# A change to a kernel

A Trainium2 kernel in raw Bass. Each change is traced through the code before it is run; then its result is given, and at the end why.

## The inputs

The reference program's inputs, by name, type and shape:

~~~text
x: float32 [4, 512, 512]
fside_BxS2xS2_0: float32 [4, 512, 512]
ctx_1024: float32 [4, 512, 256]
L0_attn_in_proj_weight: float32 [2048, 512]
L0_attn_conv1d_weight: float32 [1024, 1, 4]
L0_attn_x_proj_weight: float32 [160, 1024]
L0_attn_dt_proj_weight: float32 [1024, 128]
L0_attn_dt_proj_bias: float32 [1024]
L0_attn_A_log: float32 [1024, 16]
L0_attn_D: float32 [1024]
L0_attn_out_proj_weight: float32 [512, 1024]
L0_ffn_gate_w: float32 [16, 512]
L0_ffn_w1: float32 [16, 128, 512]
L0_ffn_w2: float32 [16, 512, 128]
L0_ffn_w3: float32 [16, 128, 512]
L0_ffn_ws_gate: float32 [512, 512]
L0_ffn_ws_up: float32 [512, 512]
L0_ffn_ws_down: float32 [512, 512]
L0_ffn_shared_gate_w: float32 [1, 512]
~~~

## The kernel

This version passes the check below. Parts that the changes do not touch are left out, as marked.

~~~python
from contextlib import ExitStack
import numpy as np
import concourse.bass as bass
from concourse import mybir
F32 = mybir.dt.float32
BF16 = mybir.dt.bfloat16
U32 = mybir.dt.uint32
ALU = mybir.AluOpType
ACT = mybir.ActivationFunctionType
AX = mybir.AxisListType
P = 128
B = 4
T = 512
D = 512
DI = 1024
NS = 16
# ... lines 17 to 21 left out
TT = T // P
KD = D // P
NBLK = DI // P
STEPS = 2
BLK_Q = NBLK // STEPS
EXP_Q = (NE + NSH) // STEPS
CN = 2
CHUNKS = NS // CN
CH_Q = BLK_Q * CHUNKS
W_RING = 4
SLOTS_E = 2
SHARED_Q = NSH // STEPS
EW = 2 * D + D
EPS_LN = 1e-5
# ... lines 36 to 41 stand in the diff
ITEMS = ([("xi", m) for m in range(8)] + [("z", 0), ("z", 1), ("bc", 0), ("dt", 0), ("z", 2), ("z", 3)]
         + [("dl", j) for j in range(8)] + [("z", m) for m in range(4, 8)])
W_ITEMS = [it for it in ITEMS if it[0] in ("xi", "z")]
W_USES = len(W_ITEMS) + NBLK
PHASES = [("g", 0), ("u", 0)]
for _i in range(1, EXP_Q):
    PHASES += [("g", _i), ("u", _i), ("d", _i - 1)]
PHASES += [("d", EXP_Q - 1)]
MLP = [("stats0", 0), ("norm0", 1), ("reduce0", 3), ("diag0", 4), ("scales0", 6), ("integers0", 8),
       ("transposed0", 10), ("h", 11), ("act", 12), ("reduce1", 13), ("diag1", 14), ("scales1", 15),
# ... lines 52 to 57 stand in the diff
def build(nc, x, w_in, conv_w, xp_w, dt_w, dt_b, a_log, d_skip, out_w, gu_w, gu_wT, dn_w, dn_wT, gate_w,
          exp_w, out):
    with ExitStack() as ctx:
        def sb(name, shape, dt=F32):
            return ctx.enter_context(nc.sbuf_tensor(name, shape, dt))
        def sem(name):
            return ctx.enter_context(nc.semaphore(name))
        bc_dram = nc.dram_tensor("bc_dram", (2 * NS, T), F32, kind="Internal").ap()
        comb_dram = nc.dram_tensor("comb_dram", (NE + 1, T), F32, kind="Internal").ap()
        ident = sb("ident", [P, P])
# ... lines 68 to 80 left out
        wst = sb("wst", [P, W_RING, 512])
        ew = sb("ew", [P, SLOTS_E, EW])
        comb_bc = sb("comb_bc", [P, SLOTS_E, T])
        x2 = sb("x2", [P, TT, D])
# ... lines 85 to 88 left out
        BB = sb("BB", [P, NS, T])
        CB = sb("CB", [P, NS, T])
        du = sb("du", [P, 1, T])
        work = sb("work", [P, 6144])
        pairs = sb("pairs", [P, 4, T])
# ... lines 94 to 103 left out
        dBu = work[:, 2048:6144].rearrange("p (s n t) -> p s n t", s=4, n=CN)
        xpad = work[:, 0:1030].rearrange("p (s t) -> p s t", s=2)
        xT = work[:, 2048:4096].rearrange("p (k t) -> p k t", k=KD)
        xn = work[:, 4096:6144].rearrange("p (k t) -> p k t", k=TT)
# ... lines 108 to 110 left out
        guwT = BB[:, 0:4, :]
        guw = CB[:, 0:4, :]
# ... lines 113 to 117 left out
        dnw = CB[:, 8:10, :].rearrange("p a (b i) -> p (a b) i", b=2)
        dnwT = CB[:, 10:12, :]
# ... lines 120 to 134 left out
        bank = [ctx.enter_context(nc.psum_tensor(f"bank{i}", [P, 512], F32)) for i in range(8)]
        acc = bank[0:4]
        accb = [t[:, :].bitcast(BF16) for t in acc]
        G, U = bank[4], bank[5]
        Y = [bank[6], bank[7]]
# ... lines 140 to 146 stand in the diff
            "ex_ready comb_ready comb_ps cT_ready comb_out init linkA linkAN linkLN linkX linkG linkO linkS linkSP sp_e_ready relu_ready sp_inv_ready sp_err_ready sum_ready").split()}
        w_in_s = [sem(f"w_in{i}") for i in range(W_RING)]
        ew_up = [sem(f"ew_up{i}") for i in range(SLOTS_E)]
        ew_down = [sem(f"ew_down{i}") for i in range(SLOTS_E)]
        bcast = [sem(f"bcast{i}") for i in range(4)]
        def wait(eng, name, value):
            s = S[name] if isinstance(name, str) else name
            if not isinstance(value, int) or value > 0:
                eng.wait_ge(s, value)
        class Chain:
            def __init__(self, eng, name, base):
                self.eng, self.sem, self.base, self.n = eng, S[name], base, 0
            def mark(self, ins):
                self.n += 1
                ins.then_inc(self.sem, 1)
            def wait(self):
                self.eng.wait_ge(self.sem, self.base + self.n)
            def __call__(self, ins):
                self.mark(ins)
                self.wait()
# ... lines 167 to 175 left out
        def _(sp):
            for dst, src in ((cw, conv_w), (dtb, dt_b), (dsk, d_skip), (A_sb, a_log), (xpw, xp_w),
                             (dtw, dt_w), (gatew, gate_w)):
                sp.dma_start(dst[:], src).then_inc(S["const_in"], 16)
            def batch_x(b):
                return x[bass.ds(b, 1), :, :].rearrange("o (t p) d -> p (o t) d", p=P)
            def weight(b, n, src):
                m = n - W_RING
                if m < 0:
                    wait(sp, "o_used", NBLK * b + m + 1)
                elif m < len(W_ITEMS):
                    sp.wait_ge(S["a_ps"], len(ITEMS) * b + ITEMS.index(W_ITEMS[m]) + 1)
# ... lines 188 to 201 stand in the diff
                        sp.wait_ge(S["bc_out"], 16 * b + 16)
                        wait(sp, "q_ready", 4 * TT * (b - 1) + 2 * TT)
                        broadcast(b, 0)
                wait(sp, "lin_ps", 2 * TT * b)
                broadcast(b, 1)
                wait(sp, "tr_done", 2 * b)
                broadcast(b, 2)
                if not isinstance(b, int):
                    comb_rows(b - 1)
                    sp.wait_ge(S["comb_out"], 16 * b)
                broadcast(b, 3)
            def broadcast(b, g):
                for half, dst in enumerate((BB, CB)):
                    rows = bc_dram[half * NS + 4 * g:half * NS + 4 * g + 4, :]
                    sp.dma_start(dst[:, 4 * g:4 * g + 4, :],
                                 rows.rearrange("n t -> (n t)").partition_broadcast(P)
                                 .rearrange("p (n t) -> p n t", n=4)).then_inc(bcast[g], 16)
            def load_e(be, jj):
                qe = STEPS * be + jj
                sp.wait_ge(S["comb_out"], 16 * be + 16)
                for i in range(EXP_Q):
                    routed = EXP_Q - SHARED_Q
                    e = jj * routed + i if i < routed else NE + jj * SHARED_Q + (i - routed)
                    src = exp_w[bass.ds(e, 1), :, :].rearrange("o p n -> p (o n)")
                    sp.wait_ge(S["u_done"], EXP_Q * qe + i + 1)
                    sp.dma_start(ew[:, i % SLOTS_E, 0:2 * D], src[:, 0:2 * D]).then_inc(ew_up[i % SLOTS_E], 16)
                    sp.wait_ge(S["down_done"], EXP_Q * qe + i + 1)
                    sp.dma_start(ew[:, i % SLOTS_E, 2 * D:3 * D], src[:, 2 * D:3 * D]).then_inc(ew_down[i % SLOTS_E], 16)
# ... lines 230 to 263 stand in the diff
            nc.gpsimd.memset(ones[:], 1.0)
            nc.gpsimd.memset(zerob[:], 0.0)
            nc.gpsimd.memset(magic[:], MAGIC)
# ... lines 267 to 269 left out
            nc.gpsimd.affine_select(out=ident[:], in_=ident[:], compare_op=ALU.not_equal, fill=1.0, base=0,
                                    pattern=[[-1, P]], channel_multiplier=1).then_inc(S["ident_done"], 1)
            pool.wait_ge(S["ident_done"], 2)
            nc.gpsimd.tensor_copy(identb[:], ident[:]).then_inc(S["const_done"], 1)
            nc.gpsimd.iota(iota[:], pattern=[[1, NE]], base=0, channel_multiplier=0,
                           allow_small_or_imprecise_dtypes=True).then_inc(S["const_done"], 1)
            def power(ready, value, dst, src, exponent, done):
                pool.wait_ge(S[ready], value)
                nc.gpsimd.tensor_tensor(dst, src, exponent, ALU.pow).then_inc(S[done], 1)
            def norm(l):
                power("var_ready", l + 1, rstd[:], mv[:, :, 1], halfpow[:, 1, :], "rstd_ready")
            def mlp_step(b, k):
                if k == "stats0":
                    norm(2 * b)
                elif k in ("reduce0", "reduce1"):
# ... lines 285 to 287 left out
                elif k == "sum":
                    norm(2 * b + 1)
            def stage_a(b, mlp):
                power("a_var_ready", b + 1, a_rstd, a_mv[:, :, 1], halfpow[:, 1, :], "a_rstd_ready")
                for n, (kind, m) in enumerate(ITEMS):
                    if kind == "dl":
                        softplus(b, m)
                    if mlp:
                        mlp_steps(mlp_step, b - 1, n, 0)
            def step(b, jj, scan, experts):
                q = STEPS * b + jj
                qe = STEPS * (b - 1) + jj
                if scan:
# ... lines 301 to 303 left out
                def chunk(c):
                    jl, s, n0 = c // CHUNKS, c % 4, CN * (c % CHUNKS)
                    if c % CHUNKS == 0:
                        dj = delta[:, bass.ds(jj * BLK_Q + jl, 1), :].rearrange("p o t -> p (o t)")
                        uj = u[:, bass.ds(jj * BLK_Q + jl, 1), :].rearrange("p o t -> p (o t)")
                        pool.wait_ge(S["dbu_ready"], ONE + CH_Q * q + c)
                        nc.gpsimd.tensor_tensor(du[:, 0, :], dj, uj, ALU.mult).then_inc(S["du_ready"], 1)
                        pool.wait_ge(S["du_ready"], BLK_Q * q + jl + 1)
                    pool.wait_ge(bcast[n0 // 4], 32 * (b + 1))
                    pool.wait_ge(S["hs_ready"], CREDIT + CH_Q * q + c - 3)
                    nc.gpsimd.tensor_tensor(
                        dBu[:, s, :, :], du[:, 0:1, :].broadcast_to([P, CN, T]),
                        BB[:, n0:n0 + CN, :], ALU.mult).then_inc(S["dbu_ready"], 1)
                def gate(i):
                    pool.wait_ge(S["t2_done"], ONE + EXP_Q * qe + i + 1)
                    pool.wait_ge(S["down_done"], EXP_Q * qe + i + 1)
# ... lines 320 to 329 stand in the diff
                nc.gpsimd.tensor_tensor(delta[:, m, :], delta[:, m, :], sp_ln[m % 2], ALU.add
                                        ).then_inc(S["sum_ready"], 1)
                pool.wait_ge(S["sum_ready"], NBLK * b + m + 1)
# ... lines 333 to 335 left out
            stage_a(0, False)
            with pool.Fori(0, STEPS) as jj:
                step(0, jj, True, False)
            with pool.Fori(1, B) as b:
                stage_a(b, True)
                with pool.Fori(0, STEPS) as jj:
                    step(b, jj, True, True)
            whole_mlp(mlp_step, B - 1)
            with pool.Fori(0, STEPS) as jj:
                step(B, jj, False, True)
        @block.scalar
# ... lines 347 to 356 stand in the diff
                    if r >= 2:
                        sc.wait_ge(S["u_ready"], NBLK * b + r - 1)
                    nc.scalar.activation(etm[:, r % 2, :], u[:, m, :], ACT.Tanh).then_inc(S["th_ready"], 1)
                for n, (kind, m) in enumerate(ITEMS):
                    sc.wait_ge(S["a_ps"], len(ITEMS) * b + n + 1)
                    ps = bank[4 + n % 4]
                    if kind == "xi":
                        if m >= 2:
                            sc.wait_ge(S["conv_done"], NBLK * b + m - 1)
# ... lines 366 to 368 left out
                    elif kind == "z":
                        if m == 0:
                            tanh_x(NBLK - 1)
                            sc.wait_ge(S["u_ready"], NBLK * b + NBLK - 1)
                        elif m == 1:
                            sc.wait_ge(S["u_ready"], NBLK * b + NBLK)
                        else:
                            sc.wait_ge(S["z_ready"], NBLK * b + m - 1)
                        nc.scalar.activation(etm[:, m % 2, :], ps[:, :], ACT.Tanh, scale=0.5
                                             ).then_inc(S["th_ready"], 1)
                    elif kind == "bc":
                        nc.scalar.copy(bcS, ps[0:2 * NS, :]).then_inc(S["bc_ready"], 1)
                    elif kind == "dt":
                        nc.scalar.copy(dtT, ps[:, :]).then_inc(S["dt_ready"], 1)
                    else:
                        s = m % 2
                        if m < 2:
                            sc.wait_ge(S["conv_done"], NBLK * (b + 1))
                        else:
                            sc.wait_ge(S["delta_ready"], NBLK * b + m - 1)
                        nc.scalar.activation(sp_e[s], ps[:, :], ACT.Abs, bias=dtb[:, m:m + 1]
                                             ).then_inc(S["linkSP"], 1)
                        sc.wait_ge(S["linkSP"], 2 * (NBLK * b + m) + 1)
                        nc.scalar.activation(sp_e[s], sp_e[s], ACT.Exp, scale=-1.0).then_inc(S["sp_e_ready"], 1)
                        sc.wait_ge(S["sp_e_ready"], NBLK * b + m + 1)
# ... lines 394 to 396 left out
                        sc.wait_ge(S["linkSP"], 2 * (NBLK * b + m) + 2)
# ... lines 398 to 401 left out
            def step(b, jj, scan, experts):
                q = STEPS * b + jj
                qe = STEPS * (b - 1) + jj
                if scan:
                    sc.wait_ge(S["delta_ready"], NBLK * (b + 1))
                def chunk(c):
                    jl, s, n0 = c // CHUNKS, c % 2, CN * (c % CHUNKS)
                    dj = delta[:, bass.ds(jj * BLK_Q + jl, 1), 1:T].rearrange("p o t -> p (o t)")
                    sc.wait_ge(S["scan_done"], 2 + CH_Q * q + c - 1)
# ... lines 411 to 413 left out
                    ins.then_inc(S["da_ready"], 1)
                def tanh_g(i):
                    sc.wait_ge(S["g_done"], EXP_Q * qe + i + 1)
                    sc.wait_ge(S["t1_done"], ONE + EXP_Q * qe + i)
                    nc.scalar.activation(etm[:, 0, :], G[:, :], ACT.Tanh, scale=0.5).then_inc(S["eth_ready"], 1)
                for p in range(CH_Q):
                    if scan:
                        chunk(p)
                    if experts and p >= 1 and p - 1 < len(PHASES) and PHASES[p - 1][0] == "g":
                        tanh_g(PHASES[p - 1][1])
            def magic_rows(b, layer, src_x, src_w):
                sc.wait_ge(S["rinv_ready"], 2 * b + layer + 1)
                for i in range(2 * TT):
                    src = (src_x if i < TT else src_w)[:, i % TT, :]
                    nc.scalar.activation(src, src, ACT.Identity, scale=rr[:, 2, i:i + 1], bias=magic[:, 0:1]
                                         ).then_inc(S["mg_ready"], 1)
            def weight_scales(b, layer):
                sc.wait_ge(S["wsc_ps"], 2 * b + layer + 1)
                nc.scalar.copy(wsc, acc[2][:, :]).then_inc(S["wsc_ready"], 1)
            def mlp_step(b, k):
                if k == "scales0":
                    magic_rows(b, 0, x1n, guw)
                elif k == "integers0":
                    weight_scales(b, 0)
                elif k == "h":
                    for t in range(TT):
                        sc.wait_ge(S["h_ready"], TT * b + t + 1)
                        nc.scalar.activation(hth[:, t, :], x1n[:, t, 0:INT], ACT.Tanh, scale=0.5
                                             ).then_inc(S["hth_ready"], 1)
                elif k == "scales1":
                    magic_rows(b, 1, act, dnw)
                elif k == "integers1":
                    weight_scales(b, 1)
                elif k == "x3":
                    sc.wait_ge(S["tr_done"], 2 * b + 2)
                    for i in range(KD):
                        nc.scalar.copy(x3T[:, i, :], acc[i][:, :]).then_inc(S["x3_ready"], 1)
                elif k == "logits":
                    sc.wait_ge(S["ex_arg"], b + 1)
                    nc.scalar.activation(pr[:, 0, :, :], pr[:, 0, :, :], ACT.Exp)
                    nc.scalar.activation(gm[:, 3, :], lg[:, :, NE], ACT.Exp, scale=-1.0).then_inc(S["ex_ready"], 1)
# ... lines 455 to 478 stand in the diff
            ve.wait_ge(S["a_exp"], 1)
            V.tensor_scalar(A_sb[:], A_sb[:], -1.0, None, ALU.mult).then_inc(S["init"], 1)
# ... lines 481 to 484 left out
            def norm_stats(l, src, st, mv, var_ready, link):
                for t in range(TT):
                    link.mark(V.bn_stats(st[:, t, :], src[:, t, :]))
                link.wait()
# ... lines 489 to 491 left out
                link.wait()
                V.tensor_scalar(mv[:, :, 1], mv[:, :, 1], EPS_LN, None, ALU.add).then_inc(S[var_ready], 1)
                assert link.n == LINKS["LN"], ("LN", link.n)
            def norm_apply(l, src, dst, mv, rstd, var_ready, rstd_ready, xn_ready):
                ve.wait_ge(S[rstd_ready], l + 1)
                ve.wait_ge(S[var_ready], l + 1)
# ... lines 498 to 504 stand in the diff
                norm_apply(b, xn, xn, a_mv, a_rstd, "a_var_ready", "a_rstd_ready", "a_xn_ready")
                link(V.memset(xpad[:, :, 0:TAPS - 1], 0.0))
# ... lines 507 to 512 stand in the diff
                    link(V.tensor_scalar(u[:, m, :], xp[:, 0:T], cw[:, m, 0:1], None, ALU.mult))
                    for j in range(1, TAPS):
                        ins = V.scalar_tensor_tensor(out=u[:, m, :], in0=xp[:, j:j + T], scalar=cw[:, m, j:j + 1],
                                                     in1=u[:, m, :], op0=ALU.mult, op1=ALU.add)
# ... lines 517 to 519 left out
                def silu_x(m):
                    ve.wait_ge(S["th_ready"], 2 * NBLK * b + m + 1)
                    V.scalar_tensor_tensor(out=u[:, m, :], in0=etm[:, m % 2, :], scalar=1.0, in1=u[:, m, :],
                                           op0=ALU.add, op1=ALU.mult).then_inc(S["u_ready"], 1)
                def silu_z(m, n):
                    ve.wait_ge(S["th_ready"], 2 * NBLK * b + NBLK + m + 1)
                    V.scalar_tensor_tensor(out=zg[:, m, :], in0=etm[:, m % 2, :], scalar=1.0,
                                           in1=bank[4 + n % 4][:, :], op0=ALU.add, op1=ALU.mult
                                           ).then_inc(S["z_ready"], 1)
                def softplus(m):
                    s = m % 2
                    ve.wait_ge(S["sp_e_ready"], NBLK * b + m + 1)
                    link(V.tensor_scalar(sp_err[s], sp_e[s], 1.0, -1.0, ALU.add, ALU.add))
# ... lines 533 to 535 left out
                for n, (kind, m) in enumerate(ITEMS):
# ... lines 537 to 540 left out
                    elif kind == "z":
# ... lines 542 to 544 left out
                    elif kind == "dl":
                        softplus(m)
                    if mlp:
# ... lines 548 to 550 left out
                assert link.n == LINKS["A"], ("A", link.n)
            def step(b, jj, scan, experts):
                q = STEPS * b + jj
                qe = STEPS * (b - 1) + jj
                if scan:
                    ve.wait_ge(S["linkA"], LINKS["A"] * (b + 1))
                def scan_chunk(c):
                    s = c % 4
                    ve.wait_ge(S["da_ready"], CH_Q * q + c + 1)
                    ve.wait_ge(S["dbu_ready"], ONE + CH_Q * q + c + 1)
                    state = dBu[:, s, :, :].rearrange("p n t -> p (n t)")
                    V.tensor_tensor_scan(state, dA[:, c % 2, :, :].rearrange("p n t -> p (n t)"), state,
                                         0.0, ALU.mult, ALU.add).then_inc(S["scan_done"], 1)
                def product(c):
                    s, n0 = c % 4, CN * (c % CHUNKS)
                    ve.wait_ge(S["scan_done"], 2 + CH_Q * q + c + 1)
                    ve.wait_ge(bcast[n0 // 4], 32 * (b + 1))
                    V.tensor_tensor(dBu[:, s, :, :], dBu[:, s, :, :], CB[:, n0:n0 + CN, :], ALU.mult
                                    ).then_inc(S["prod_done"], 1)
# ... lines 570 to 583 stand in the diff
                    V.scalar_tensor_tensor(out=zjl, in0=ujl, scalar=0.5, in1=zjl, op0=ALU.mult, op1=ALU.mult
                                           ).then_inc(S["y_done"], 1)
                def expert_gate(i):
                    ve.wait_ge(S["eth_ready"], EXP_Q * qe + i + 1)
                    ve.wait_ge(S["hm_ready"], ONE + EXP_Q * qe + i)
                    V.scalar_tensor_tensor(out=etm[:, 1, :], in0=etm[:, 0, :], scalar=1.0, in1=G[:, :],
                                           op0=ALU.add, op1=ALU.mult).then_inc(S["t1_done"], 1)
                def expert_up(i):
                    ve.wait_ge(S["u_done"], DOWN_CREDIT + EXP_Q * qe + i + 1)
                    ve.wait_ge(S["t1_done"], ONE + EXP_Q * qe + i + 1)
                    V.tensor_tensor(etm[:, 1, :], etm[:, 1, :], U[:, :], ALU.mult).then_inc(S["t2_done"], 1)
                for p in range(CH_Q + 1):
# ... lines 596 to 608 stand in the diff
                            expert_gate(PHASES[p - 2][1])
                        if 2 <= p < len(PHASES) + 2 and PHASES[p - 2][0] == "u":
                            expert_up(PHASES[p - 2][1])
            def finish(be):
                ve.wait_ge(S["moe_done"], be + 1)
                for t in range(TT):
                    V.tensor_tensor(x2[:, t, :], x2[:, t, :], acc[t][:, :], ALU.add).then_inc(S["fin_done"], 1)
            class Quant:
                def __init__(self, b, layer):
                    self.b, self.layer, self.r = b, layer, 2 * b + layer
                    self.x, self.w, self.wT = ((x1n, guw, guwT), (act, dnw, dnwT))[layer]
                    self.width = (D, INT)[layer]
                    self.kt = self.width // P
                def link(self, first):
                    before = sum(QUANT_LINKS[0]) if self.layer else 0
                    return Chain(ve, "linkX", sum(map(sum, QUANT_LINKS)) * self.b + before
                                 + sum(QUANT_LINKS[self.layer][:first]))
                def reduce(self):
# ... lines 627 to 638 left out
                    link.wait()
# ... lines 640 to 654 left out
                def scales(self):
                    link = self.link(2)
                    ve.wait_ge(S["sbc_ps"], self.r + 1)
                    for src, row, r0 in ((self.w, acc[0], TT), (self.x, acc[1], 0)):
                        for t in range(TT):
                            link.mark(V.tensor_tensor(src[:, t, :], src[:, t, :], row[:, 0:self.width], ALU.mult))
                        link.wait()
                        for t in range(TT):
                            link.mark(V.tensor_reduce(rr[:, 0, r0 + t:r0 + t + 1], src[:, t, :], AX.X, ALU.max,
                                                      apply_absolute_value=True))
                    link.wait()
                    link(V.tensor_scalar(rr[:, 1, :], rr[:, 0, :], EPS_Q, 1.0 / QMAX, ALU.max, ALU.mult))
                    V.reciprocal(rr[:, 2, :], rr[:, 1, :]).then_inc(S["rinv_ready"], 1)
                    for t in range(TT):
                        V.tensor_scalar(dg[:, t, :], ident[:], rr[:, 1, TT + t:TT + t + 1], None, ALU.mult
                                        ).then_inc(S["wdiag_ready"], 1)
                    assert link.n == QUANT_LINKS[self.layer][2], ("scales", link.n)
                def integers(self):
                    for i in range(2 * TT):
                        ve.wait_ge(S["mg_ready"], 2 * TT * self.r + i + 1)
                        src, o = (self.x if i < TT else self.w)[:, i % TT, :], (i % TT) * self.width
                        V.tensor_scalar(q_rows[i // TT][:, o:o + self.width], src, MAGIC, QMAX,
# ... lines 677 to 685 left out
                    ve.wait_ge(S["lin_ps"], TT * self.r + t + 1)
                    V.scalar_tensor_tensor(out=x1n[:, t, :], in0=acc[t][:, :], scalar=rr[:, 1, t:t + 1], in1=wsc,
                                           op0=ALU.mult, op1=ALU.mult).then_inc(S[ready], 1)
# ... lines 689 to 695 stand in the diff
                link_o = TT * 4 * b
                q = Quant(b, 1 if k.endswith("1") or k == "sum" else 0)
                if k == "stats0":
                    ve.wait_ge(S["linkO"], link_o + TT)
                    norm_stats(2 * b, x2, st, mv, "var_ready", Chain(ve, "linkLN", LINKS["LN"] * 2 * b))
                elif k in ("norm0", "norm1"):
                    norm_apply(2 * b + int(k[-1]), x2, x1n, mv, rstd, "var_ready", "rstd_ready", "xn_ready")
                elif k in ("reduce0", "reduce1"):
                    q.reduce()
                elif k in ("diag0", "diag1"):
                    q.diag()
                elif k in ("scales0", "scales1"):
                    q.scales()
                elif k in ("integers0", "integers1"):
                    q.integers()
                elif k in ("transposed0", "transposed1"):
                    q.transposed()
                elif k == "h":
# ... lines 714 to 716 left out
                elif k == "act":
                    for t in range(TT):
                        ve.wait_ge(S["hth_ready"], TT * b + t + 1)
                        V.scalar_tensor_tensor(out=act[:, t, :], in0=hth[:, t, :], scalar=1.0, in1=x1n[:, t, 0:INT],
                                               op0=ALU.add, op1=ALU.mult).then_inc(S["linkO"], 1)
# ... lines 722 to 725 left out
                elif k == "sum":
# ... lines 727 to 729 left out
                    for t in range(TT):
                        ve.wait_ge(S["linkO"], link_o + 2 * TT + t + 1)
                        V.tensor_tensor(x2[:, t, :], x2[:, t, :], x1n[:, t, :], ALU.add).then_inc(S["linkO"], 1)
# ... lines 733 to 740 left out
            def logits(b):
# ... lines 742 to 747 left out
                assert link.n == LINKS["G"][0], ("G0", link.n)
            def router(b):
                link = Chain(ve, "linkG", sum(LINKS["G"]) * b + LINKS["G"][0])
                ve.wait_ge(S["ex_ready"], b + 1)
                link(V.tensor_reduce(gm[:, 1, :], pr[:, 0, :, :], AX.X, ALU.add))
                link(V.reciprocal(gm[:, 2, :], gm[:, 1, :]))
                link.mark(V.tensor_tensor(pr[:, 0, :, :], pr[:, 0, :, :], rows(gm[:, 2, :]), ALU.mult))
                link.wait()
# ... lines 756 to 758 left out
                link.wait()
# ... lines 760 to 762 left out
                link.wait()
                link(V.tensor_copy(topf[:, 0, :, :], topi[:, :, 0:2]))
                link(V.tensor_tensor(gm[:, 4, :], top[:, :, 0], top[:, :, 1], ALU.add))
# ... lines 766 to 773 left out
                    link(V.tensor_tensor(pr[:, 1 + i, :, :], pr[:, 1 + i, :, :], rows(topf[:, 1, :, i]), ALU.mult))
                link(V.tensor_tensor(comb[:, :, 0:NE], pr[:, 1, :, :], pr[:, 2, :, :], ALU.add))
                link(V.tensor_scalar(gm[:, 3, :], gm[:, 3, :], 1.0, None, ALU.add))
# ... lines 777 to 792 stand in the diff
            finish(B - 1)
        @block.tensor
        def _(pe):
            mm = nc.tensor.matmul
            pe.wait_ge(S["const_in"], 16 * 7)
            pe.wait_ge(S["const_done"], 2)
            def norm_transposes(l, src, dst, xn_ready, done):
                for t in range(TT):
                    pe.wait_ge(S[xn_ready], TT * l + t + 1)
# ... lines 802 to 809 stand in the diff
                for kind, m in ITEMS:
                    freed.append({"xi": ("xpad_ready", NBLK * b + m + 1), "z": ("z_ready", NBLK * b + m + 1),
                                  "bc": ("bc_ready", b + 1), "dt": ("dt_ready", b + 1),
                                  "dl": ("relu_ready", NBLK * b + m + 1)}[kind])
                for n, (kind, m) in enumerate(ITEMS):
                    if mlp and n > 0:
                        mlp_steps(mlp_step, b - 1, n - 1, PE_BEHIND - 1)
                    ps = bank[4 + n % 4]
                    if n >= 4:
                        pe.wait_ge(S[freed[n - 4][0]], freed[n - 4][1])
                    if kind in ("xi", "z"):
                        pe.wait_ge(w_in_s[used % W_RING], 16 * (W_USES // W_RING * b + used // W_RING + 1))
                        for k in range(KD):
                            ins = mm(ps[:, :], wst[:, used % W_RING, k * P:(k + 1) * P], xT[:, k, :],
                                     start=(k == 0), stop=(k == KD - 1))
                        used += 1
                    elif kind == "bc":
                        pe.wait_ge(S["u_ready"], NBLK * (b + 1))
                        for k in range(NBLK):
                            ins = mm(ps[0:2 * NS, :], xpw[:, k, DTR:DTR + 2 * NS], u[:, k, :],
                                     start=(k == 0), stop=(k == NBLK - 1))
                    elif kind == "dt":
                        for k in range(NBLK):
                            ins = mm(ps[:, :], xpw[:, k, 0:DTR], u[:, k, :], start=(k == 0), stop=(k == NBLK - 1))
                    else:
                        pe.wait_ge(S["dt_ready"], b + 1)
                        ins = mm(ps[:, :], dtw[:, m * P:(m + 1) * P], dtT, start=True, stop=True)
                    ins.then_inc(S["a_ps"], 1)
                if mlp:
                    mlp_steps(mlp_step, b - 1, len(ITEMS) - 1, PE_BEHIND - 1)
                pe.wait_ge(S["z_ready"], NBLK * (b + 1))
            def step(b, jj, scan, experts):
                q = STEPS * b + jj
# ... lines 843 to 853 stand in the diff
                        pe.wait_ge(ew_up[sl], 16 * (EXP_Q // SLOTS_E * qe + i // SLOTS_E + 1))
                        pe.wait_ge(S["t1_done"], ONE + EXP_Q * qe + i)
                    if kind == "u":
                        pe.wait_ge(S["t2_done"], ONE + EXP_Q * qe + i)
                    if kind in "gu":
                        o = 0 if kind == "g" else D
                        for k in range(KD):
                            ins = mm((G if kind == "g" else U)[:, :], ew[:, sl, o + k * P:o + (k + 1) * P], x3T[:, k, :],
                                     start=(k == 0), stop=(k == KD - 1))
                        ins.then_inc(S["g_done" if kind == "g" else "u_done"], 1)
                    else:
                        pe.wait_ge(S["hm_ready"], ONE + EXP_Q * qe + i + 1)
                        pe.wait_ge(ew_down[sl], 32 * (EXP_Q // SLOTS_E * qe + i // SLOTS_E + 1))
                        for t in range(TT):
# ... lines 868 to 878 stand in the diff
                for t in range(TT):
                    mm(acc[t][:, :], zerob[:], zeros4,
                       start=True, stop=False, skip_group_check=True)
            def experts_end():
                for t in range(TT):
                    ins = mm(acc[t][:, :], zerob[:], zeros4, start=False, stop=True, skip_group_check=True)
                ins.then_inc(S["moe_done"], 1)
            zeros4 = zerob[:, 0:P].rearrange("p (o c) -> p o c", o=1).broadcast_to([P, 4, P])
            def mlp_step(b, k):
                layer = int(k[-1]) if k[-1] in "01" else 0
                r, kt = 2 * b + layer, (KD, 2)[layer]
                if k in ("norm0", "norm1"):
                    norm_transposes(2 * b + layer, x1n, acc, "xn_ready", "tr_done")
                elif k in ("diag0", "diag1"):
                    pe.wait_ge(S["diag_ready"], 2 * (KD + 2) * b + (2 * (KD + 2) if layer else 2 * KD))
                    for dst, d0 in ((acc[0], 0), (acc[1], 4)):
                        for i in range(kt):
                            ins = mm(dst[:, i * P:(i + 1) * P], ones[:], dg[:, d0 + i, :], start=True, stop=True)
                    ins.then_inc(S["sbc_ps"], 1)
                elif k in ("scales0", "scales1"):
                    pe.wait_ge(S["wdiag_ready"], TT * (r + 1))
                    for i in range(TT):
                        ins = mm(acc[2][:, i * P:(i + 1) * P], ones[:], dg[:, i, :], start=True, stop=True)
                    ins.then_inc(S["wsc_ps"], 1)
                elif k in ("integers0", "integers1"):
# ... lines 904 to 915 left out
                elif k in ("transposed0", "transposed1"):
                    pe.wait_ge(S["qT_ready"], 2 * r + 2)
                    for t in range(TT):
                        for f in range(kt):
                            ins = mm(acc[t][:, :], q_cols[0][:, f * T + t * P:f * T + (t + 1) * P],
                                     q_cols[1][:, f * T:(f + 1) * T], start=(f == 0), stop=(f == kt - 1))
                        ins.then_inc(S["lin_ps"], 1)
                elif k == "act":
                    for t in range(TT):
                        pe.wait_ge(S["a_ready"], TT * b + t + 1)
                        for f in range(INT // P):
                            ins = nc.tensor.transpose(acc[f][:, t * P:(t + 1) * P], act[:, t, f * P:(f + 1) * P],
                                                      ident[:])
                    ins.then_inc(S["xc_ps"], 1)
                elif k == "x3":
                    pe.wait_ge(S["x3_ready"], KD * (b + 1))
                    for t in range(TT):
                        for f in range(KD):
                            ins = mm(acc[0][:, t * (NE + 1):(t + 1) * (NE + 1)], x3T[:, f, t * P:(t + 1) * P],
                                     gatew[:, f, :], start=(f == 0), stop=(f == KD - 1))
                    ins.then_inc(S["lg_ps"], 1)
                elif k == "router":
                    pe.wait_ge(S["comb_ready"], b + 1)
# ... lines 939 to 965 stand in the diff
                step(B, jj, False, True)
            experts_end()
def kernel(**a):
# ... lines 969 to 985 left out
    arrays = {
# ... lines 987 to 995 left out
        "gu_w": np.stack([tiles(w) for w in gu]),
        "gu_wT": np.stack([cols(w) for w in gu]),
        "dn_w": np.stack([tiles(w) for w in dn]),
        "dn_wT": np.stack([cols(w) for w in dn]),
# ... lines 1000 to 1011 left out
~~~

## The check

Each version is built for the chip and then run in the instruction-level simulator with its race detector on. The run must end, and the outputs must be finite and agree with the reference within bounds. A version can fail by a data race, a semaphore race, a deadlock, NaN or inf, wrong values, a read of memory that it has not written, or a refusal by the build. The simulator fills memory that was never written with NaN and refuses most reads of bytes that still belong to an earlier tile.

## Change 1, to the kernel above

~~~diff
--- before.py
+++ after.py
@@ -36,6 +36,11 @@
 EPS_Q = 1e-6
 QMAX = 127.0
 MAGIC = 1.5 * 2.0 ** 23
+QUADS = CHUNKS // 2
+QUAD_Q = CH_Q // 2
+QUADS_V = 2
+QUADS_P = QUAD_Q - QUADS_V
+TWO = 2
 CREDIT = 4
 ONE = 1
 DOWN_CREDIT = SLOTS_E
@@ -52,6 +57,7 @@
        ("integers1", 16), ("transposed1", 18), ("sum", 19), ("norm1", 20), ("x3", 21), ("logits", 22),
        ("router", 24)]
 PE_BEHIND = 3
+NSUM_BEHIND = 2
 TH_ORDER = [("xi", m) for m in range(8)] + [("z", m) for m in range(8)]
 LINKS = {"A": 42, "LN": 8, "G": (2, 22)}
 QUANT_LINKS = ((4 + 4 + 2, 2, 17), (2 + 2 + 2, 2, 17))
@@ -140,7 +146,7 @@
         S = {n: sem(n) for n in (
             "const_in a_var_ready a_rstd_ready a_xn_ready a_tr_done zero_done ident_done const_done a_exp x_in x_res var_ready rstd_ready xn_ready tr_done xT_ready a_ps "
             "xpad_ready conv_done th_ready u_ready z_ready bc_ready bc_out dt_ready delta_ready "
-            "du_ready dbu_ready da_ready scan_done prod_done hs_ready nsum_done y_done "
+            "quad_ready quad_v_ready du_ready dbu_ready da_ready scan_done prod_done hs_ready nsum_done y_done "
             "g_done u_done eth_ready t1_done t2_done hm_ready down_done moe_done fin_done out_done "
             "o_used xw_in xc_ps s_arg s_pow diag_ready sbc_ps rinv_ready wdiag_ready mg_ready wsc_ps "
             "wsc_ready q_ready qT_ps qT_ready lin_ps h_ready hth_ready a_ready x3_ready lg_ps ex_arg "
@@ -188,14 +194,17 @@
                 else:
                     sp.wait_ge(S["o_used"], NBLK * b + m - len(W_ITEMS) + 1)
                 sp.dma_start(wst[:, n % W_RING, :], src).then_inc(w_in_s[n % W_RING], 16)
-            def load_a(b):
+            def load_x(b):
                 wait(sp, "hs_ready", 0 if isinstance(b, int) else CREDIT + STEPS * CH_Q * b)
                 sp.dma_start(xn, batch_x(b)).then_inc(S["x_in"], 16)
+            def load_a(b):
                 n = 0
                 for kind, m in ITEMS:
                     if kind in ("xi", "z"):
                         weight(b, n, w_in[m + (NBLK if kind == "z" else 0)])
                         n += 1
+                        if n == W_RING and not isinstance(b, int):
+                            load_mlp(b - 1)
                     if (kind, m) == ("z", 3):
                         sp.wait_ge(S["bc_ready"], 1 + b)
                         sp.dma_start(bc_dram, bcS).then_inc(S["bc_out"], 16)
@@ -230,34 +239,37 @@
                     src = comb_dram[bass.ds(e, 1), :] if i < routed else comb_dram[NE:NE + 1, :]
                     sp.dma_start(comb_bc[:, i % SLOTS_E, :], src.rearrange("o t -> (o t)").partition_broadcast(P)
                                  ).then_inc(ew_down[i % SLOTS_E], 16)
-            def load_o(b):
+            def load_res(b):
                 sp.wait_ge(S["prod_done"], STEPS * CH_Q * (b + 1))
                 sp.dma_start(x1n, batch_x(b)).then_inc(S["x_res"], 16)
-                for k in range(NBLK):
+            def load_o(b, ks):
+                for k in ks:
                     weight(b, len(W_ITEMS) + k, out_w[k])
-                for dst, src in ((guw, gu_w), (guwT, gu_wT), (dnw, dn_w), (dnwT, dn_wT)):
+            def load_mlp(b):
+                for dst, src in ((guwT, gu_wT), (guw, gu_w), (dnw, dn_w), (dnwT, dn_wT)):
                     sp.dma_start(dst, src[bass.ds(b, 1)].rearrange("o p k n -> p (o k) n")
                                  ).then_inc(S["xw_in"], 16)
-            def store(be):
-                sp.wait_ge(S["fin_done"], TT * be + TT)
-                sp.dma_start(out[bass.ds(be, 1), :, :].rearrange("o (t p) d -> p (o t) d", p=P), x2[:]
-                             ).then_inc(S["out_done"], 16)
             def comb_rows(b):
                 sp.wait_ge(S["cT_ready"], b + 1)
                 sp.dma_start(comb_dram, cT).then_inc(S["comb_out"], 16)
+            load_x(0)
             load_a(0)
-            load_o(0)
+            load_o(0, range(W_RING))
             with sp.Fori(1, B) as b:
+                load_x(b)
+                load_res(b - 1)
+                load_o(b - 1, range(W_RING, NBLK))
                 load_a(b)
+                load_o(b, range(W_RING))
                 with sp.Fori(0, STEPS) as jj:
                     load_e(b - 1, jj)
-                store(b - 1)
-                load_o(b)
+            load_res(B - 1)
+            load_mlp(B - 1)
+            load_o(B - 1, range(W_RING, NBLK))
             comb_rows(B - 1)
             with sp.Fori(0, STEPS) as jj:
                 load_e(B - 1, jj)
-            store(B - 1)
-            sp.wait_ge(S["out_done"], 16 * B)
+            sp.wait_ge(S["out_done"], ONE + 16 * B)
         @block.gpsimd
         def _(pool):
             nc.gpsimd.memset(ident[:], 0.0).then_inc(S["zero_done"], 1)
@@ -320,10 +332,16 @@
                     pool.wait_ge(ew_down[i % SLOTS_E], 32 * (EXP_Q // SLOTS_E * qe + i // SLOTS_E + 1))
                     nc.gpsimd.tensor_tensor(hm[:, i % 2, :], etm[:, 1, :], comb_bc[:, i % SLOTS_E, :],
                                             ALU.mult).then_inc(S["hm_ready"], 1)
+                def quad(c):
+                    pool.wait_ge(S["hs_ready"], CREDIT + CH_Q * q + c + 1)
+                    nc.gpsimd.tensor_tensor(pairs[:, c % 4 - 1, :], pairs[:, c % 4 - 1, :], pairs[:, c % 4, :],
+                                            ALU.add).then_inc(S["quad_ready"], 1)
                 for p in range(CH_Q):
                     if scan:
                         chunk(p)
-                    if experts and p - 2 >= 0 and ("u", p - 2) and p - 2 < len(PHASES) and PHASES[p - 2][0] == "u":
+                        if experts and p >= 5 and p % 2 == 1:
+                            quad(p - 4)
+                    if experts and 2 <= p < len(PHASES) + 2 and PHASES[p - 2][0] == "u":
                         gate(PHASES[p - 2][1])
             def softplus(b, m):
                 pool.wait_ge(S["sp_inv_ready"], NBLK * b + m + 1)
@@ -347,10 +365,15 @@
         def _(sc):
             sc.wait_ge(S["const_in"], 16 * 7)
             nc.scalar.activation(A_sb[:], A_sb[:], ACT.Exp).then_inc(S["a_exp"], 1)
-            def stage_a(b, mlp):
+            def head(b):
                 sc.wait_ge(S["a_tr_done"], b + 1)
                 for k in range(2):
                     nc.scalar.copy(xT[:, k, :], bank[4 + k][:, :]).then_inc(S["xT_ready"], 1)
+            def store(be):
+                sc.wait_ge(S["fin_done"], ONE + TT * be + TT)
+                sc.dma_start(out[bass.ds(be, 1), :, :].rearrange("o (t p) d -> p (o t) d", p=P), x2[:]
+                             ).then_inc(S["out_done"], 16)
+            def stage_a(b, mlp):
                 def tanh_x(m):
                     r = m
                     sc.wait_ge(S["conv_done"], NBLK * b + m + 1)
@@ -455,24 +478,29 @@
             def combine_rows(b):
                 sc.wait_ge(S["comb_ps"], b + 1)
                 nc.scalar.copy(cT, acc[1][0:NE + 1, :]).then_inc(S["cT_ready"], 1)
+            head(0)
             stage_a(0, False)
             with sc.Fori(0, STEPS) as jj:
                 step(0, jj, True, False)
             with sc.Fori(1, B) as b:
+                head(b)
                 stage_a(b, True)
                 combine_rows(b - 1)
                 with sc.Fori(0, STEPS) as jj:
                     step(b, jj, True, True)
+                store(b - 1)
             whole_mlp(mlp_step, B - 1)
             combine_rows(B - 1)
             with sc.Fori(0, STEPS) as jj:
                 step(B, jj, False, True)
+            store(B - 1)
         @block.vector
         def _(ve):
             V = nc.vector
-            for i, (free, n) in enumerate((("scan_done", 2), ("y_done", 2), ("hs_ready", CREDIT), ("nsum_done", CREDIT),
+            for i, (free, n) in enumerate((("scan_done", 2), ("y_done", 2), ("hs_ready", CREDIT), ("nsum_done", TWO),
                                            ("t1_done", ONE), ("t2_done", ONE), ("hm_ready", ONE),
-                                           ("dbu_ready", ONE), ("u_done", DOWN_CREDIT), ("down_done", DOWN_CREDIT))):
+                                           ("dbu_ready", ONE), ("u_done", DOWN_CREDIT), ("down_done", DOWN_CREDIT),
+                                           ("fin_done", ONE), ("out_done", ONE))):
                 V.memset(comb_bc[:, 0, i:i + 1], 0.0).then_inc(S[free], n)
             ve.wait_ge(S["const_in"], 16 * 7)
             V.tensor_scalar(cw[:], cw[:], 0.5, None, ALU.mult).then_inc(S["init"], 1)
@@ -498,7 +526,7 @@
                 for t in range(TT):
                     V.tensor_scalar(dst[:, t, :], src[:, t, :], mv[:, t, 0:1], rstd[:, t:t + 1],
                                     ALU.subtract, ALU.mult).then_inc(S[xn_ready], 1)
-            def stage_a(b, mlp):
+            def head(b):
                 link = Chain(ve, "linkA", LINKS["A"] * b)
                 ve.wait_ge(S["x_in"], 16 * (b + 1))
                 norm_stats(b, xn, a_st, a_mv, "a_var_ready", Chain(ve, "linkAN", LINKS["LN"] * b))
@@ -507,6 +535,9 @@
                 ve.wait_ge(S["a_tr_done"], b + 1)
                 for k in range(2, KD):
                     V.tensor_copy(xT[:, k, :], bank[4 + k][:, :]).then_inc(S["xT_ready"], 1)
+            def stage_a(b, mlp):
+                link = Chain(ve, "linkA", LINKS["A"] * b)
+                link.n = 1
                 def conv(m):
                     xp = xpad[:, m % 2, :]
                     ve.wait_ge(S["xpad_ready"], NBLK * b + m + 1)
@@ -570,14 +601,21 @@
                 def pair_sum(c):
                     s = c % 4
                     ve.wait_ge(S["prod_done"], CH_Q * q + c + 1)
-                    ve.wait_ge(S["nsum_done"], CREDIT + CH_Q * q + c - 3)
+                    ve.wait_ge(S["nsum_done"], TWO + QUAD_Q * (q - STEPS) + c // 2 - 1)
                     V.tensor_tensor(pairs[:, s, :], dBu[:, s, 0, :], dBu[:, s, 1, :], ALU.add
                                     ).then_inc(S["hs_ready"], 1)
+                def quad(c):
+                    ve.wait_ge(S["hs_ready"], CREDIT + CH_Q * q + c + 1)
+                    V.tensor_tensor(pairs[:, c % 4 - 1, :], pairs[:, c % 4 - 1, :], pairs[:, c % 4, :], ALU.add
+                                    ).then_inc(S["quad_v_ready"], 1)
                 def gated(jl):
                     ujl = u[:, bass.ds(jj * BLK_Q + jl, 1), :].rearrange("p o t -> p (o t)")
                     zjl = zg[:, bass.ds(jj * BLK_Q + jl, 1), :].rearrange("p o t -> p (o t)")
                     djl = dsk[:, bass.ds(jj * BLK_Q + jl, 1)]
-                    ve.wait_ge(S["nsum_done"], CREDIT + CH_Q * q + CHUNKS * (jl + 1))
+                    if experts:
+                        ve.wait_ge(S["nsum_done"], TWO + QUAD_Q * (q - STEPS) + QUADS * (jl + 1))
+                    else:
+                        ve.wait_ge(S["hs_ready"], CREDIT + CH_Q * q + CHUNKS * (jl + 1))
                     V.scalar_tensor_tensor(out=ujl, in0=ujl, scalar=djl, in1=Y[jl % 2][:, :], op0=ALU.mult,
                                            op1=ALU.add).then_inc(S["linkS"], 1)
                     ve.wait_ge(S["linkS"], BLK_Q * q + jl + 1)
@@ -596,13 +634,17 @@
                     if scan:
                         if p < CH_Q:
                             scan_chunk(p)
-                        if p >= 1:
+                        if p >= 1 and experts:
                             pair_sum(p - 1)
                         if p < CH_Q:
                             product(p)
+                        if experts and p == CH_Q - 1:
+                            quad(CH_Q - 3)
                         if p == CH_Q:
+                            if experts:
+                                quad(CH_Q - 1)
                             gated(BLK_Q - 1)
-                        elif p % CHUNKS == 2 and p > CHUNKS:
+                        elif p % CHUNKS == 4 and p > CHUNKS:
                             gated(p // CHUNKS - 1)
                     if experts:
                         if 2 <= p < len(PHASES) + 2 and PHASES[p - 2][0] == "g":
@@ -689,7 +731,7 @@
             def residual(b):
                 ve.wait_ge(S["o_used"], NBLK * (b + 1))
                 ve.wait_ge(S["x_res"], 16 * (b + 1))
-                wait(ve, "out_done", 16 * b)
+                ve.wait_ge(S["out_done"], ONE + 16 * b)
                 for t in range(TT):
                     V.tensor_tensor(x2[:, t, :], x1n[:, t, :], acc[t][:, :], ALU.add).then_inc(S["linkO"], 1)
             def mlp_step(b, k):
@@ -777,16 +819,18 @@
                 link(V.reciprocal(gm[:, 3, :], gm[:, 3, :]))
                 V.tensor_scalar(comb[:, :, NE], gm[:, 3, :], 0.5, None, ALU.mult).then_inc(S["comb_ready"], 1)
                 assert link.n == LINKS["G"][1], ("G1", link.n)
+            head(0)
             stage_a(0, False)
             with ve.Fori(0, STEPS) as jj:
                 step(0, jj, True, False)
-            residual(0)
             with ve.Fori(1, B) as b:
+                head(b)
+                residual(b - 1)
                 stage_a(b, True)
                 with ve.Fori(0, STEPS) as jj:
                     step(b, jj, True, True)
                 finish(b - 1)
-                residual(b)
+            residual(B - 1)
             whole_mlp(mlp_step, B - 1)
             with ve.Fori(0, STEPS) as jj:
                 step(B, jj, False, True)
@@ -802,8 +846,9 @@
                     for k in range(KD):
                         ins = nc.tensor.transpose(dst[k][:, t * P:(t + 1) * P], src[:, t, k * P:(k + 1) * P], ident[:])
                 ins.then_inc(S[done], 1)
+            def head(b):
+                norm_transposes(b, xn, bank[4:8], "a_xn_ready", "a_tr_done")
             def stage_a(b, mlp):
-                norm_transposes(b, xn, bank[4:8], "a_xn_ready", "a_tr_done")
                 pe.wait_ge(S["xT_ready"], KD * (b + 1))
                 used = 0
                 freed = []
@@ -843,11 +888,21 @@
                 qe = STEPS * (b - 1) + jj
                 def nsum(c):
                     jl, s = c // CHUNKS, c % 4
-                    pe.wait_ge(S["hs_ready"], CREDIT + CH_Q * q + c + 1)
-                    if c % CHUNKS == 0:
+                    first, last = c % CHUNKS == (1 if experts else 0), c % CHUNKS == CHUNKS - 1
+                    if first:
                         pe.wait_ge(S["y_done"], 2 + BLK_Q * q + jl - 1)
-                    mm(Y[jl % 2][:, :], ident[:], pairs[:, s, :], start=(c % CHUNKS == 0),
-                       stop=(c % CHUNKS == CHUNKS - 1)).then_inc(S["nsum_done"], 1)
+                    if experts:
+                        if c // 2 < QUADS_P:
+                            pe.wait_ge(S["quad_ready"], QUADS_P * (q - STEPS) + c // 2 + 1)
+                        else:
+                            pe.wait_ge(S["quad_v_ready"], QUADS_V * (q - STEPS) + c // 2 - QUADS_P + 1)
+                        mm(Y[jl % 2][:, :], ident[:], pairs[:, s - 1, :], start=first, stop=last
+                           ).then_inc(S["nsum_done"], 1)
+                    else:
+                        pe.wait_ge(S["prod_done"], CH_Q * q + c + 1)
+                        mm(Y[jl % 2][:, :], ident[:], dBu[:, s, 0, :], start=first, stop=False)
+                        mm(Y[jl % 2][:, :], ident[:], dBu[:, s, 1, :], start=False, stop=last
+                           ).then_inc(S["hs_ready"], 1)
                 def phase(kind, i):
                     sl = i % SLOTS_E
                     if kind == "g":
@@ -868,11 +923,12 @@
                             ins = mm(acc[t][:, :], hm[:, i % 2, t * P:(t + 1) * P], ew[:, sl, 2 * D:3 * D],
                                      start=False, stop=False, skip_group_check=True)
                         ins.then_inc(S["down_done"], 1)
-                for p in range(CH_Q):
+                for p in range(CH_Q + NSUM_BEHIND):
                     if experts and p < len(PHASES):
                         phase(*PHASES[p])
-                    if scan:
-                        nsum(p)
+                    c = p - NSUM_BEHIND
+                    if scan and c >= 0 and (not experts or c % 2 == 1):
+                        nsum(c)
             def experts_begin(b):
                 pe.wait_ge(S["x3_ready"], KD * b)
                 pe.wait_ge(S["cT_ready"], b)
@@ -939,27 +995,30 @@
                     for t in range(TT):
                         ins = nc.tensor.transpose(acc[1][0:NE + 1, t * P:(t + 1) * P], comb[:, t, :], ident[:])
                     ins.then_inc(S["comb_ps"], 1)
-            def mixer_out(b):
-                wait(pe, "fin_done", TT * b)
+            def mixer_out(b, ks):
+                pe.wait_ge(S["fin_done"], ONE + TT * b)
                 pe.wait_ge(S["y_done"], 2 + NBLK * (b + 1))
-                for k in range(NBLK):
+                for k in ks:
                     n = len(W_ITEMS) + k
                     pe.wait_ge(w_in_s[n % W_RING], 16 * (W_USES // W_RING * b + n // W_RING + 1))
                     for t in range(TT):
                         ins = mm(acc[t][:, :], zg[:, k, t * P:(t + 1) * P], wst[:, n % W_RING, :],
                                  start=(k == 0), stop=(k == NBLK - 1))
                     ins.then_inc(S["o_used"], 1)
+            head(0)
             stage_a(0, False)
             with pe.Fori(0, STEPS) as jj:
                 step(0, jj, True, False)
-            mixer_out(0)
             with pe.Fori(1, B) as b:
+                mixer_out(b - 1, range(NBLK // 2))
+                head(b)
+                mixer_out(b - 1, range(NBLK // 2, NBLK))
                 stage_a(b, True)
                 experts_begin(b)
                 with pe.Fori(0, STEPS) as jj:
                     step(b, jj, True, True)
                 experts_end()
-                mixer_out(b)
+            mixer_out(B - 1, range(NBLK))
             whole_mlp(mlp_step, B - 1)
             experts_begin(B)
             with pe.Fori(0, STEPS) as jj:
~~~

### Trace

1. The hunks in order:
 - Constants: `QUADS`=4, `QUAD_Q`=16, `QUADS_V`=2, `QUADS_P`=14, `TWO`=2, `NSUM_BEHIND`=2. Two semaphores, `quad_ready` and `quad_v_ready`.
 - SP: `load_x`, `load_res` and `load_mlp` are split off; MLP weights load after the fourth stage-A weight, with `guwT` before `guw`; output weights load in two halves; the store leaves SP.
 - Pool: `quad` on `pairs`, and a simplified gate condition.
 - Scalar: `head` split off, plus `store` on its own DMA queue.
 - Vector: credits for `nsum_done`, `fin_done` and `out_done`; `head` split off; `pair_sum` only with experts; `quad`; `gated` moved to p%8==4; `residual` after the next `head`.
 - PE: `head` between two halves of `mixer_out`; `nsum` rewritten and run two trips late.

2. Sizes: BLK_Q=4, CHUNKS=8, CH_Q=32. Pool runs `quad(p - 4)` for odd p from 5 to 31, so c=1,3,...,27, which is 14 sums. Vector runs `quad(CH_Q - 3)`=29 and `quad(31)`. PE uses `quad_ready` for c//2<14 and `quad_v_ready` for 14 and 15. The counts agree, with bases `q - STEPS` zero at q=2, the first step with experts.

3. Are pair slots overwritten early? Quad 1 writes slot 0 from slots 0 and 1, and PE reads `pairs[:, s - 1, :]`, slot 0. `pair_sum(4)` waits for `TWO + ... + 1`, one completed nsum, which is c=1. `pair_sum(0)` of the next step waits for 15 of the previous 16, covering the quad of c=28,29. `pair_sum(2)` waits for all 16. At q=2 the value is 1 and the credit is 2. Odd slots are read by the quad, which precedes its nsum. Every slot closes. Pool's quad waits `hs_ready` through c, and Vector's quads wait likewise on their own sums.

4. Batch 0 has no pair sums. PE waits `prod_done` CH_Q*q+c+1, reads both halves of dBu slot c%4 and increments `hs_ready` on the second matmul. Pool's `chunk(c)` waits for CREDIT+32q+c-3, meaning c-4 was consumed. The TensorE page of the Trainium skill says matmuls complete in program order, so one increment covers both reads. Does `hs_ready` mix increments when Vector takes over at q=2? The last `gated` of q=1 waits for CREDIT+64, all of PE's increments, before Vector's first. The initial credits precede `prod_done` on Vector. That closes.

5. Y banks: first is c%8==0 without experts and 1 with, last is 7. The wait `2 + BLK_Q*q + jl - 1` means block jl-2 was gated. `gated(0)` at p=12 waits for four nsums with experts, or CREDIT+32q+8 without. Each names c=7, the last of block 0. PE is then writing the other Y bank. Start flags occur once per group.

6. Can the delayed nsum deadlock? PE nsum(c) at trip c+2 needs Pool's quad at Pool trip c+4. Pool must first pass the gates of phases up to c+1, needing Vector trip c+3, which holds `pair_sum(c+2)`. For odd c that needs nsum(c-2), issued at PE trip c. For c=9, Vector p=12 also holds `gated(0)`, needing nsum(7), PE trip 9. At the end, `pair_sum(30)` at Vector 31 needs nsum(27), whose Pool quad follows `chunk(31)`; that chunk needs only `pair_sum(27)`. The last nsum(31) at PE trip 33 needs Vector's p=32 quad, which has no later PE need. A d phase at PE trip 3i+1 needs Pool trip 3i-1 and Vector trip 3i-1, hence nsum up to 3i-5 at PE trip 3i-3. An earlier trip each time, so there is no cycle.

7. SP and PE around the loop edge, b=1. `load_x(1)` waits for CREDIT+64, so dBu, which shares `work` with xn, was read by PE. For later b the pair sums give the same. `load_res(0)` waits prod_done 64. Output weights k=0..3 were loaded after batch 0's stage A, so PE can run k=0..3; SP's k=4..7 wait for o_used 1..4. PE `head` needs xn from Vector, which does not need the second half. Weight n=0 of stage A waits for o_used 8b-3, its slot's user k=4. The second half then runs and `residual` waits for 8b. No cycle appears, and `w_in_s` counts keep their ring order 16..23.

8. Banks: the first half accumulates in 0..3, and `head` transposes into 4..7 after Vector's `a_xn_ready`, which follows the last `gated` and expert reads. Clearing bits there touches only those banks. `xT` lands on dBu slots 0 and 1 after `a_tr_done`, behind the last nsum. `zg` is rewritten only after `residual` saw o_used 8b, so the second half's reads are safe.

9. `load_mlp(b - 1)` writes parts of BB and CB. SP already waited prod_done 64b in `load_res`, and every product follows its dBu, so both tensors are consumed. The transfer precedes the `reduce0` at item 3, since weights 0..3 need only o_used. The swapped order matters only if a wait on `xw_in` names part of the group; the lines with that wait are left out. Nothing printed shows one.

10. Link counts: `head` makes one `link` call, the xpad memset, since statistics use `linkAN`. `link.n = 1` in `stage_a` resumes exactly there, keeping the 42 total.

11. Store: Scalar waits fin_done ONE+4be+4, then reads x2. `residual(b-1)` waits out_done ONE+16(b-1): 1 at b=1, 17 at b=2 after store(0). The final residual waits 49, SP ends on 65. `mixer_out(b-1)` waits fin_done ONE+4(b-1), so acc was drained. ACT may issue plain DMAs.

12. `out_done` now takes a Vector +1 before any DMA. The DMA page of the Trainium skill advises a dedicated semaphore that is 0 at first DMA use. Here the store follows fin_done, which follows the credit on Vector, and only one store is in flight, so each wait needs the full 16. The arithmetic is sound, but whether a tool objects stays open.

13. In the last tail `load_res(3)`, `load_mlp(3)` and k=4..7 follow in that order, with o_used 25 coming from preloaded weights. In `step(B, ...)` scan is False, so no quad or nsum runs.

14. No fault follows from the printed lines. The riskiest access is Vector's reuse of `pairs` under a Pool read and PE read, closed by `nsum_done` at `TWO + QUAD_Q * (q - STEPS) + c // 2 - 1`. The remaining doubt is the credited DMA semaphore and the unseen `xw_in` wait. A pass is expected.

Verdict before the run: it passes the check (chance of passing: 82 in 100).

### Result

The version passed the check.

## Why change 1 passed

A near version deadlocked:

~~~text
DeadlockException: Deadlock detected!
simulate(): machine quiescent with 14 timeline(s) still parked — deadlock:
  Core 0: DVE waits for PE, PE waits for DVE.
  The program has branches, so an instruction said to be still to come may never run.
  Core 0: DVE is stuck at I-7698 (FusedRegOps, just before kernel.py:615): nsum_done (Sem134) is 2 and must be >= 6. PE I-6682 (Matmult, kernel.py:895) would add 1, but comes 451 instructions after I-5971, where PE is stuck; 15 more instructions would add to it.
[cut]
~~~

From that version to this one (the hunks that bear on the fault; 5 others are left out):

~~~diff
--- before.py
+++ after.py
@@ -601,5 +602,5 @@
                     s = c % 4
                     ve.wait_ge(S["prod_done"], CH_Q * q + c + 1)
-                    ve.wait_ge(S["nsum_done"], TWO + QUAD_Q * q + c // 2 - 1)
+                    ve.wait_ge(S["nsum_done"], TWO + QUAD_Q * (q - STEPS) + c // 2 - 1)
                     V.tensor_tensor(pairs[:, s, :], dBu[:, s, 0, :], dBu[:, s, 1, :], ALU.add
                                     ).then_inc(S["hs_ready"], 1)
@@ -612,5 +613,8 @@
                     zjl = zg[:, bass.ds(jj * BLK_Q + jl, 1), :].rearrange("p o t -> p (o t)")
                     djl = dsk[:, bass.ds(jj * BLK_Q + jl, 1)]
-                    ve.wait_ge(S["nsum_done"], TWO + QUAD_Q * q + QUADS * (jl + 1))
+                    if experts:
+                        ve.wait_ge(S["nsum_done"], TWO + QUAD_Q * (q - STEPS) + QUADS * (jl + 1))
+                    else:
+                        ve.wait_ge(S["hs_ready"], CREDIT + CH_Q * q + CHUNKS * (jl + 1))
                     V.scalar_tensor_tensor(out=ujl, in0=ujl, scalar=djl, in1=Y[jl % 2][:, :], op0=ALU.mult,
                                            op1=ALU.add).then_inc(S["linkS"], 1)
~~~

It could most easily have broken where `nsum` changes its signal. In batch 0 (`experts` False) the two matmuls increment only `hs_ready`; `nsum_done` moves only with experts, 16 times a step, from q=2. So `gated` branches: without experts it waits `hs_ready` at `CREDIT + CH_Q * q + CHUNKS * (jl + 1)`, and with experts `nsum_done` at `TWO + QUAD_Q * (q - STEPS) + QUADS * (jl + 1)`.

The near version had one wait, `TWO + QUAD_Q * q + QUADS * (jl + 1)`. At q=0, jl=0 that is 2+0+4=6, while the semaphore holds the credit 2: the message's numbers. The PE matmul it names, with 15 more, matches the 16 expert-step increments, which lie beyond PE's stall. DVE likely sits in `gated(0)` at p=12, with products 0 to 12 issued. PE likely waits for `prod_done` 14 at c=13; the message does not name that semaphore.

`pair_sum` had the same wrong base: at q=2, c=0 it would ask for 33 where 2 are present. That stall was not reached (not run). The base `q - STEPS` makes it 1. The deciding rule, that a wait must count only increments some executed branch makes, comes from the code and is confirmed by the message.

The trace in hindsight. Steps 2 to 5 decided it: the `q - STEPS` base, the switch of incrementer on `hs_ready`, and both branches of `gated`. Step 6 generalises too far with "needs Pool trip 3i-1". If i is the index of the `PHASES` loop this fails at i=1: u0 is `PHASES[1]`, so its gate is at Pool trip 3, not 2. The last down phase is at PE trip 3*EXP_Q-1, outside "PE trip 3i+1". The conclusion survives, since `pair_sum(2)` at Vector trip 3 needs no `nsum` of its own step, only those of earlier steps. The other numbers recount correctly. Step 9 rested on left-out `xw_in` waits; the pass settles that for the check. It also settles that the checker accepts step 12's credit on `out_done`, but not the DMA page's rule, zero at first DMA use, on a chip.

To carry over. When a producer signals a different semaphore in some loop steps, recount every consumer's target per branch, and start its base at the first step that really increments it.
